# A change to a kernel

A Trainium2 kernel in raw Bass. Each change is traced through the code before it is run; then its result is given, and at the end why.

## The inputs

From the reference program:

~~~python
kernel_name = 'mk_adj_resnorm_d4_adj_r2_c7b944'
~~~

The reference program's inputs, by name, type and shape:

~~~text
x: float32 [4096, 128]
adj: float32 [4096, 4096]
L0_gnn_W_msg: float32 [128, 128]
L0_gnn_b_msg: float32 [128]
L0_gnn_W_ih: float32 [384, 128]
L0_gnn_W_hh: float32 [384, 128]
L0_gnn_b_ih: float32 [384]
L0_gnn_b_hh: float32 [384]
L1_gnn_embed: float32 [128, 128]
L1_gnn_layer: float32 [256, 128]
L1_gnn_embed_bias: float32 [128]
L1_gnn_layer_bias: float32 [128]
L2_gnn_H_v: float32 [128, 1]
L3_gnn_v_node_feats: float32 [4096, 128]
L3_gnn_uv_W1: float32 [128, 128]
L3_gnn_uv_b1: float32 [128]
L3_gnn_uv_W2: float32 [128, 128]
L3_gnn_uv_b2: float32 [128]
L3_gnn_uv_W3: float32 [128, 128]
L3_gnn_uv_b3: float32 [128]
L3_gnn_vu_W1: float32 [128, 128]
L3_gnn_vu_b1: float32 [128]
L3_gnn_vu_W2: float32 [128, 128]
L3_gnn_vu_b2: float32 [128]
L3_gnn_vu_W3: float32 [128, 128]
L3_gnn_vu_b3: float32 [128]
~~~

## The kernel

This version passes the check below. Lines that stand in the diff are not repeated here, as marked.

~~~python
import concourse.bass as bass
from concourse import mybir
from contextlib import ExitStack
FP32 = mybir.dt.float32
ALU = mybir.AluOpType
ACT = mybir.ActivationFunctionType
AX = mybir.AxisListType
N, F = 4096, 128
P = 128
TILES = N // P
BW = 512
BLOCKS = N // BW
QT = BW // P
CHUNKS = TILES // QT
NEG = -1e9
EPS = 1e-7
MAX_TANH = 1.0 - 1e-6
LN_EPS = 1e-5
SLOPE = 0.01
# ... lines 20 to 25 stand in the diff
class Steps:
    def __init__(self, engine, sem):
        self.engine, self.sem, self.n = engine, sem, 0
    def then(self, instruction):
        self.n += 1
        instruction.then_inc(self.sem, 1)
        self.engine.wait_ge(self.sem, self.n)
    def restart(self):
        self.engine.sem_clear(self.sem)
        self.n = 0
def small_before(layer, b):
# ... lines 37 to 43 stand in the diff
        def sem(name):
            return ctx.enter_context(nc.semaphore(name))
        ring = sb("ring", CHUNKS, QT, BW)
        nodes = [sb(f"nodes{i}", TILES, F) for i in range(4)]
        x_in, x_gru, lifted, top_part = nodes
        x_hyper, x_attn = x_gru, lifted
        rounds = [x_attn, x_in, x_gru, x_in, x_gru]
        written = [x_in, x_gru, x_in, x_gru, None]
        xT = sb("xT", N)
        w = sb("w", W_ALL, P)
        cols = sb("cols", C_ALL)
        bias_rz = sb("bias_rz", 2)
# ... lines 56 to 70 stand in the diff
        s_out = sb("s_out", 2 * QT)
        sc = sb("sc", 24, QT)
        acc = ctx.enter_context(nc.psum_tensor("acc", [P, 2, BW], FP32))
        epi = ctx.enter_context(nc.psum_tensor("epi", [P, 6, BW], FP32))
        e = [epi[:, i, :] for i in range(6)]
        adj_loaded = [sem(f"adj_loaded{c}") for c in range(CHUNKS)]
        adj_used = sem("adj_used")
        params_loaded = sem("params_loaded")
        feats_loaded = sem("feats_loaded")
        consts_ready = sem("consts_ready")
        bias_ready = sem("bias_ready")
        agg_copied = sem("agg_copied")
        mm_done = sem("mm_done")
        act_part = sem("act_part")
        dve_part = sem("dve_part")
        gate_lin = sem("gate_lin")
        gate_new = sem("gate_new")
        gate_rz = sem("gate_rz")
        ln_out = sem("ln_out")
        w_copied = sem("w_copied")
        top_copied = sem("top_copied")
# ... lines 92 to 104 stand in the diff
        block = ctx.enter_context(nc.Block())
        @block.sync
        def _(sp):
            sp.dma_start(w[:, :, :], weights).then_inc(params_loaded, 16)
            sp.dma_start(cols[:, :], columns).then_inc(params_loaded, 16)
            sp.dma_start(brow[:, :, :].rearrange("p r f -> p (r f)"),
                         rows.to_broadcast([P, R_ALL * F])).then_inc(params_loaded, 16)
            def load(g, b, c, first=False):
# ... lines 113 to 118 stand in the diff
                if c == 0:
                    sp.dma_start(x_in[:, QT:, :], x_nodes[:, QT:, :]).then_inc(feats_loaded, 16)
            sp.dma_start(xT[:, :], x_feats).then_inc(feats_loaded, 16)
# ... lines 122 to 128 stand in the diff
            steps = Steps(pool, pool_steps)
            steps.then(nc.gpsimd.memset(ident[:, :], 0.0))
            nc.gpsimd.affine_select(out=ident[:, :], in_=ident[:, :], compare_op=ALU.not_equal,
                                    fill=1.0, base=0, pattern=[[-1, P]],
                                    channel_multiplier=1).then_inc(consts_ready, 1)
            nc.gpsimd.memset(ones[:, :], 1.0).then_inc(consts_ready, 1)
            def store(b):
# ... lines 136 to 141 stand in the diff
        def _(pe):
            def mm(o, lhsT, rhs, start=True, stop=True):
                return nc.tensor.matmul(o, lhsT, rhs, start=start, stop=stop)
            def weight(k):
                return w[:, k, :]
            def gru_msg(b):
                pe.wait_ge(agg_copied, b + 1)
                mm(e[0][:, :], weight(W_MSG), aggT[:, :]).then_inc(mm_done, 1)
            def gru_gates(b):
                pe.wait_ge(act_part, b * 2 + 1)
                feats = xT[:, bass.ds(b * BW, BW)]
                for g in range(2):
                    mm(e[1 + g][:, :], weight(W_IH + g), t[0][:, :], stop=False)
                    mm(e[1 + g][:, :], weight(W_HH + g), feats, start=False)
                mm(e[3][:, :], weight(W_IH + 2), t[0][:, :])
                mm(e[4][:, :], weight(W_HH + 2), feats).then_inc(mm_done, 1)
            def to_nodes(dst, src, done):
                for q in range(QT):
                    last = nc.tensor.transpose(dst[:, q * P:(q + 1) * P],
                                               src[:, q * P:(q + 1) * P], ident[:, :])
                last.then_inc(done, 1)
            def gru_turn(b):
                pe.wait_ge(dve_part, b + 1)
                to_nodes(e[5], t[3], mm_done)
            def gru_turn_back(b):
                pe.wait_ge(ln_out, b + 1)
                to_nodes(e[0], t[4], mm_done)
            def gru_embed(b):
                pe.wait_ge(act_part, b * 2 + 2)
                for k, o in ((W_EMBED, e[1]), (W_TOP, e[2])):
                    for q in range(QT):
                        s = slice(q * P, (q + 1) * P)
                        last = mm(o[:, s], t[5][:, s], weight(k))
                last.then_inc(mm_done, 1)
            def hyper_out(b):
                pe.wait_ge(agg_copied, b + (BLOCKS + 1))
                for q in range(QT):
                    s = slice(q * P, (q + 1) * P)
                    mm(e[0][:, s], aggT[:, s], weight(W_BOT))
# ... lines 181 to 189 stand in the diff
                def first(b):
# ... lines 191 to 207 stand in the diff
                    slots[p][c](b)
            def aggregate(p, value, b, bank, before, first=False):
                g = b + p * BLOCKS
                for c in range(CHUNKS):
                    if p and first:
                        pe.wait_ge(nodes_ready, (p - 1) * BLOCKS + c + 1)
                    pe.wait_ge(adj_loaded[c], g * 16 + 16)
                    for q in range(QT):
                        j = c * QT + q
                        last = mm(acc[:, bank, :], value[:, j, :], ring[:, c, q, :],
                                  start=j == 0, stop=j == TILES - 1)
# ... lines 219 to 259 stand in the diff
        def _(act):
            def aggregated(p, b):
                act.wait_ge(adj_used, (b + p * BLOCKS) * CHUNKS + CHUNKS)
            def temps_free(p, b):
                if 0 < p < PASSES - 1:
                    act.wait_ge(nodes_ready, b + p * BLOCKS)
                elif not isinstance(b, int):
                    act.wait_ge(nodes_ready if p == 0 else out_ready, b)
            def small(layer, b, k, func):
                act.wait_ge(small_asked, small_before(layer, b) + k)
                nc.scalar.activation(s_out[:, :], s_in[:, :], func).then_inc(small_done, 1)
            def gru(b):
                aggregated(GRU, b)
                nc.scalar.activation(aggT[:, :], acc[:, b % 2, :], ACT.Copy).then_inc(agg_copied, 1)
                temps_free(GRU, b)
                act.wait_ge(mm_done, mm_before(GRU, b) + 1)
                nc.scalar.activation(t[0][:, :], e[0][:, :], ACT.Relu,
                                     bias=cols[:, C_MSG:C_MSG + 1]).then_inc(act_part, 1)
                act.wait_ge(mm_done, mm_before(GRU, b) + 2)
                for g in range(2):
                    last = nc.scalar.activation(t[1 + g][:, :], e[1 + g][:, :], ACT.Sigmoid,
                                                bias=bias_rz[:, g:g + 1])
                last.then_inc(gate_rz, 1)
                act.wait_ge(gate_lin, b + 1)
                nc.scalar.activation(t[3][:, :], t[1][:, :], ACT.Tanh,
                                     bias=cols[:, C_IH + 2:C_IH + 3]).then_inc(gate_new, 1)
                small(GRU, b, 1, ACT.Sqrt)
                act.wait_ge(ln_out, b + 1)
                nc.scalar.activation(x_gru[:, bass.ds(b * QT, QT), :].rearrange("p q f -> p (q f)"),
                                     t[4][:, :], ACT.Copy)
                act.wait_ge(mm_done, mm_before(GRU, b) + 4)
                nc.scalar.activation(t[5][:, :], e[0][:, :], ACT.Copy).then_inc(act_part, 1)
                act.wait_ge(mm_done, mm_before(GRU, b) + 5)
                nc.scalar.activation(t[0][:, :], e[1][:, :], ACT.Copy).then_inc(w_copied, 1)
                nc.scalar.activation(top_part[:, bass.ds(b * QT, QT), :].rearrange("p q f -> p (q f)"),
                                     e[2][:, :], ACT.Copy).then_inc(top_copied, 1)
                for k, func in enumerate((ACT.Sqrt, ACT.Ln, ACT.Tanh, ACT.Sqrt, ACT.Ln)):
                    small(GRU, b, k + 2, func)
            def hyper(b):
                aggregated(HYPER, b)
                nc.scalar.activation(aggT[:, :], acc[:, b % 2, :], ACT.Copy)
# ... lines 301 to 313 stand in the diff
                nc.scalar.activation(aggT[:, :], acc[:, b % 2, :], ACT.Copy).then_inc(agg_copied, 1)
                temps_free(p, b)
                for k in range(2):
                    act.wait_ge(mm_done, mm_before(p, b) + (k + 1))
                    c = (C_UV, C_VU)[r % 2] + k
                    nc.scalar.activation(t[2 + k][:, :], e[k][:, :], ACT.Identity,
                                         bias=cols[:, c:c + 1]).then_inc(hidden_lin, 1)
                if p == PASSES - 1:
                    small(p, b, 1, ACT.Sqrt)
            act.wait_ge(params_loaded, 48)
            act.wait_ge(bias_ready, 1)
            gru(0)
            with act.Fori(1, BLOCKS) as b:
# ... lines 327 to 335 stand in the diff
                    mlp(r, b)
            mlp(ROUNDS - 1, 0)
            with act.Fori(1, BLOCKS) as b:
                mlp(ROUNDS - 1, b)
        @block.vector
        def _(dve):
            v = nc.vector
            steps = Steps(dve, dve_steps)
            then = steps.then
            row = [sc[:, k, :] for k in range(24)]
            A, B, C, R, Q = row[:5]
            HALF = slice(0, QT)
            REST = slice(QT, 2 * QT)
            def at(buffer, b):
                return buffer[:, bass.ds(b * QT, QT), :]
            def tiles(x):
                return x[:, :].rearrange("p (q f) -> p q f", q=QT)
            def per_row(x):
                return x.unsqueeze(2).to_broadcast([P, QT, F])
            def per_feature(k):
                return brow[:, k, :].unsqueeze(1).to_broadcast([P, QT, F])
            def tt(o, a, b, op):
                return v.tensor_tensor(o, a, b, op)
            def ts(o, a, s1, s2, op0, op1=None):
                return v.tensor_scalar(o, a, s1, s2, op0, *([op1] if op1 is not None else []))
            def stt(o, a, s, b, op0, op1):
                return v.scalar_tensor_tensor(o, a, s, b, op0, op1)
            def ask(layer, b, k, instruction):
                instruction.then_inc(small_asked, 1)
                dve.wait_ge(small_done, small_before(layer, b) + k)
            def layernorm(y, o, layer, b, k, done):
                for q in range(QT):
                    last = v.bn_stats(stats[:, q, :], y[:, q, :])
                then(last)
                for q in range(QT):
                    last = v.bn_aggr(mv[:, q, :], stats[:, q, :])
                then(last)
                ask(layer, b, k, ts(s_in[:, HALF], mv[:, :, 1], LN_EPS, None, ALU.add))
                then(v.reciprocal(row[5], s_out[:, HALF]))
                for q in range(QT):
                    last = ts(o[:, q, :], y[:, q, :], mv[:, q, 0:1], row[5][:, q:q + 1],
                              ALU.subtract, ALU.mult)
                done(last)
            def atanh_over(n, o, layer, b, k):
                c, u, lg, small, sq, near = row[6:12]
                then(ts(c, n, MAX_TANH, None, ALU.min))
                ts(u, c, -1.0, 1.0, ALU.mult, ALU.add)
                then(tt(sq, c, c, ALU.mult))
                then(v.reciprocal(u, u))
                ask(layer, b, k, stt(s_in[:, HALF], c, 1.0, u, ALU.add, ALU.mult))
                then(ts(small, sq, 1 / 9, 1 / 7, ALU.mult, ALU.add))
                for term in (1 / 5, 1 / 3, 1.0):
                    then(tt(small, small, sq, ALU.mult))
                    then(ts(small, small, term, None, ALU.add))
                then(tt(small, small, c, ALU.mult))
                then(ts(lg, s_out[:, HALF], 0.5, None, ALU.mult))
                then(tt(small, small, lg, ALU.subtract))
                then(ts(near, c, 0.125, None, ALU.is_lt))
                then(tt(small, small, near, ALU.mult))
                then(tt(lg, lg, small, ALU.add))
                then(v.reciprocal(u, n))
                then(tt(o, lg, u, ALU.mult))
            def mobius(y, root, bias, layer, b, k):
                nu, th, x2, xy, den = row[12:17]
                then(tt(nu, C, root, ALU.mult))
                then(ts(nu, nu, EPS, None, ALU.max))
                ask(layer, b, k, v.tensor_copy(s_in[:, HALF], nu))
                then(v.reciprocal(nu, nu))
                then(tt(th, s_out[:, HALF], C, ALU.mult))
                then(tt(th, th, nu, ALU.mult))
                then(tt(x2, th, th, ALU.mult))
                then(tt(x2, x2, Q, ALU.mult))
                then(stt(xy, th, 2.0, R, ALU.mult, ALU.mult))
                then(ts(xy, xy, 1.0, None, ALU.add))
                then(stt(den, x2, bias_sq[:, bias:bias + 1], xy, ALU.mult, ALU.add))
                then(ts(den, den, EPS, None, ALU.max))
                then(v.reciprocal(den, den))
                then(ts(xy, xy, bias_sq[:, bias:bias + 1], None, ALU.add))
                then(tt(xy, xy, th, ALU.mult))
                then(tt(A, xy, den, ALU.mult))
                then(ts(x2, x2, -1.0, 1.0, ALU.mult, ALU.add))
                then(tt(B, x2, den, ALU.mult))
            def moved(y, o, scratch, bias):
                tt(tiles(o), tiles(y), per_row(A), ALU.mult)
                then(tt(tiles(scratch), per_feature(bias), per_row(B), ALU.mult))
                then(tt(o[:, :], o[:, :], scratch[:, :], ALU.add))
            def gru(b):
                feats = xT[:, bass.ds(b * BW, BW)]
                dve.wait_ge(gate_rz, b + 1)
                then(stt(t[1][:, :], e[4][:, :], cols[:, C_HH + 2:C_HH + 3], t[1][:, :],
                         ALU.add, ALU.mult))
                tt(t[1][:, :], t[1][:, :], e[3][:, :], ALU.add).then_inc(gate_lin, 1)
                dve.wait_ge(gate_new, b + 1)
                then(tt(t[1][:, :], feats, t[3][:, :], ALU.subtract))
                then(tt(t[1][:, :], t[1][:, :], t[2][:, :], ALU.mult))
                then(tt(t[1][:, :], t[1][:, :], t[3][:, :], ALU.add))
                tt(t[3][:, :], feats, t[1][:, :], ALU.add).then_inc(dve_part, 1)
                dve.wait_ge(mm_done, mm_before(GRU, b) + 3)
                layernorm(tiles(e[5]), tiles(t[4]), GRU, b, 1, lambda i: i.then_inc(ln_out, 1))
                dve.wait_ge(w_copied, b + 1)
                dve.wait_ge(ln_out, b + 1)
                tt(t[5][:, :], t[4][:, :], t[4][:, :], ALU.mult)
                tt(t[2][:, :], t[0][:, :], t[0][:, :], ALU.mult)
                then(tt(tiles(t[3]), tiles(t[0]), per_feature(R_EMBED), ALU.mult))
                v.tensor_reduce(s_in[:, HALF], tiles(t[5]), AX.X, ALU.add)
                v.tensor_reduce(R, tiles(t[3]), AX.X, ALU.add)
                then(v.tensor_reduce(Q, tiles(t[2]), AX.X, ALU.add))
                v.tensor_copy(x_sq[:, bass.ds(b * QT, QT)], s_in[:, HALF])
                ask(GRU, b, 2, v.tensor_copy(s_in[:, REST], Q))
                norm, root = row[17], row[18]
                ts(norm, s_out[:, HALF], EPS, None, ALU.max)
                then(v.tensor_copy(root, s_out[:, REST]))
                atanh_over(norm, C, GRU, b, 3)
                mobius(t[0], root, 0, GRU, b, 4)
                moved(t[0], t[1], t[2], R_EMBED)
                then(tt(t[2][:, :], t[1][:, :], t[1][:, :], ALU.mult))
                v.tensor_reduce(s_in[:, HALF], tiles(t[2]), AX.X, ALU.add).then_inc(small_asked, 1)
                dve.wait_ge(small_done, small_before(GRU, b) + 5)
                then(ts(norm, s_out[:, HALF], EPS, None, ALU.max))
                atanh_over(norm, C, GRU, b, 6)
                tt(at(lifted, b), tiles(t[1]), per_row(C), ALU.mult).then_inc(nodes_ready, 1)
            def hyper(b):
                dve.wait_ge(mm_done, mm_before(HYPER, b) + 1)
                qa, na, beta, root = row[17], row[18], row[19], row[20]
                v.tensor_copy(qa, e[1][:, 0:QT])
                ask(HYPER, b, 1, v.tensor_copy(s_in[:, HALF], e[1][:, 0:QT]))
                then(ts(na, s_out[:, HALF], EPS, None, ALU.max))
                ask(HYPER, b, 2, v.tensor_copy(s_in[:, HALF], na))
                then(v.reciprocal(na, na))
                then(tt(beta, s_out[:, HALF], na, ALU.mult))
                tt(tiles(t[0]), tiles(e[0]), per_row(beta), ALU.mult)
                then(tt(qa, qa, beta, ALU.mult))
                dve.wait_ge(top_copied, b + 1)
                tt(tiles(t[0]), tiles(t[0]), at(top_part, b), ALU.add)
                then(tt(qa, qa, beta, ALU.mult))
                tt(s_in[:, HALF], qa, x_sq[:, bass.ds(b * QT, QT)], ALU.add)
                tt(t[1][:, :], t[0][:, :], t[0][:, :], ALU.mult)
                then(tt(tiles(t[2]), tiles(t[0]), per_feature(R_LAYER), ALU.mult))
                v.tensor_reduce(R, tiles(t[2]), AX.X, ALU.add)
                then(v.tensor_reduce(Q, tiles(t[1]), AX.X, ALU.add))
                ask(HYPER, b, 3, v.tensor_copy(s_in[:, REST], Q))
                ts(na, s_out[:, HALF], EPS, None, ALU.max)
                then(v.tensor_copy(root, s_out[:, REST]))
                atanh_over(na, C, HYPER, b, 4)
                mobius(t[0], root, 1, HYPER, b, 5)
                moved(t[0], t[1], t[2], R_LAYER)
                then(tt(tiles(t[1]), tiles(t[1]), at(x_gru, b), ALU.add))
# ... lines 483 to 539 stand in the diff
                p = MLP0 + r
                for k in range(2):
                    dve.wait_ge(hidden_lin, 2 * b + (2 * r * BLOCKS + k + 1))
                    leaky(t[k][:, :], t[2 + k][:, :]).then_inc(dve_part, 1)
                dve.wait_ge(mm_done, mm_before(p, b) + 3)
                then(tt(tiles(t[4]), tiles(e[2]), per_feature((R_UV, R_VU)[r % 2]), ALU.add))
                if p < PASSES - 1:
                    leaky(at(written[r], b), tiles(t[4])).then_inc(nodes_ready, 1)
                else:
                    then(leaky(t[5][:, :], t[4][:, :]))
                    then(tt(tiles(t[5]), tiles(t[5]), at(x_attn, b), ALU.add))
                    layernorm(tiles(t[5]), at(top_part, b), p, b, 1,
                              lambda i: i.then_inc(out_ready, 1))
            dve.wait_ge(params_loaded, 48)
            v.tensor_tensor(bias_rz[:, :], cols[:, C_IH:C_IH + 2], cols[:, C_HH:C_HH + 2], ALU.add)
            v.memset(s_in[:, :], 1.0)
            for k, r in enumerate((R_EMBED, R_LAYER)):
                then(tt(t[k][:, 0:F], brow[:, r, :], brow[:, r, :], ALU.mult))
                last = v.tensor_reduce(bias_sq[:, k:k + 1], t[k][:, 0:F], AX.X, ALU.add)
            last.then_inc(bias_ready, 1)
            dve.wait_ge(bias_ready, 1)
            dve.wait_ge(feats_loaded, 48)
            with dve.Fori(0, BLOCKS) as b:
                steps.restart()
                gru(b)
# ... lines 565 to 582 stand in the diff
                    steps.restart()
                    mlp(r, b)
def kernel(x, adj, L0_gnn_W_msg, L0_gnn_b_msg, L0_gnn_W_ih, L0_gnn_W_hh, L0_gnn_b_ih, L0_gnn_b_hh,
           L1_gnn_embed, L1_gnn_layer, L1_gnn_embed_bias, L1_gnn_layer_bias, L2_gnn_H_v,
           L3_gnn_v_node_feats, L3_gnn_uv_W1, L3_gnn_uv_b1, L3_gnn_uv_W2, L3_gnn_uv_b2,
           L3_gnn_uv_W3, L3_gnn_uv_b3, L3_gnn_vu_W1, L3_gnn_vu_b1, L3_gnn_vu_W2, L3_gnn_vu_b2,
           L3_gnn_vu_W3, L3_gnn_vu_b3):
    import numpy as np
    import concourse.bacc as bacc
    from concourse.bass_utils import run_bass_kernel_spmd
# ... lines 593 to 598 stand in the diff
         a(L1_gnn_layer)[:F], a(L1_gnn_layer)[F:], a(L3_gnn_uv_W1), a(L3_gnn_uv_W2),
         a(L3_gnn_uv_W3), a(L3_gnn_vu_W1), a(L3_gnn_vu_W2), a(L3_gnn_vu_W3)], axis=1)
    columns = np.stack(
        [a(L0_gnn_b_msg), *a(L0_gnn_b_ih).reshape(3, F), *a(L0_gnn_b_hh).reshape(3, F),
         a(L3_gnn_uv_b1), a(L3_gnn_uv_b2), a(L3_gnn_vu_b1), a(L3_gnn_vu_b2)], axis=1)
# ... lines 604 to 610 stand in the diff
    nc = bacc.Bacc("TRN2", target_bir_lowering=False, num_devices=1)
    args = [nc.dram_tensor(k, v.shape, FP32, kind="ExternalInput").ap() for k, v in arrays.items()]
    args.append(nc.dram_tensor("out", (P, TILES, F), FP32, kind="ExternalOutput").ap())
    build(nc, *args)
    r = run_bass_kernel_spmd(nc, [arrays], core_ids=[0])
    return np.ascontiguousarray(np.asarray(r.results[0]["out"]).transpose(1, 0, 2)).reshape(N, F)
~~~

## The check

Each version is built for the chip and then run in the instruction-level simulator with its race detector on. The run must end, and the outputs must be finite and agree with the reference within bounds. A version can fail by a data race, a semaphore race, a deadlock, NaN or inf, wrong values, a read of memory that it has not written, or a refusal by the build. The simulator fills memory that was never written with NaN and refuses most reads of bytes that still belong to an earlier tile.

## Change 1, to the kernel above

~~~diff
--- before.py
+++ after.py
@@ -20,6 +20,9 @@
 GRU, HYPER, ATTN, MLP0, ROUNDS = 0, 1, 2, 3, 5
 PASSES = MLP0 + ROUNDS
 SMALL = {GRU: 6, HYPER: 6, ATTN: 1}
+GROUPS, TURN_BUFS = TILES // QT, 4
+HALF_ROW = N // 2
+LOWEST = -3.0e38
 (W_MSG, W_IH, W_HH, W_EMBED, W_TOP, W_BOT, W_UV, W_VU, W_ALL) = (0, 1, 4, 7, 8, 9, 10, 13, 16)
 (C_MSG, C_IH, C_HH, C_UV, C_VU, C_ALL) = (0, 1, 4, 7, 9, 11)
 R_EMBED, R_LAYER, R_HV, R_UV, R_VU, R_ALL = range(6)
@@ -37,7 +40,7 @@
     at = {GRU: 0, HYPER: SMALL[GRU] * BLOCKS, ATTN: (SMALL[GRU] + SMALL[HYPER]) * BLOCKS,
           PASSES - 1: (SMALL[GRU] + SMALL[HYPER] + SMALL[ATTN]) * BLOCKS}[layer]
     return b * SMALL.get(layer, 1) + at
-def build(nc, adj, x_nodes, x_feats, weights, columns, rows, out):
+def build(nc, adj, adj_rows, x_nodes, x_feats, weights, columns, rows, out):
     with ExitStack() as ctx:
         def sb(name, *shape):
             return ctx.enter_context(nc.sbuf_tensor(name, [P, *shape], FP32))
@@ -56,15 +59,18 @@
         brow = sb("brow", R_ALL, F)
         ident = sb("ident", P)
         ones = sb("ones", P)
-        score = sb("score", TILES)
         x_sq = sb("x_sq", TILES)
         bias_sq = sb("bias_sq", 2)
         aggT = sb("aggT", BW)
         sqT = sb("sqT", BW)
         t = [sb(f"t{i}", BW) for i in range(6)]
-        big = sb("big", QT, BW)
-        valid = sb("valid", 2, BW)
-        mx = sb("mx", QT, BW)
+        score_row = xT
+        mask = sb("mask", HALF_ROW)
+        turned = [sb(f"turned{i}", BW) for i in range(TURN_BUFS)]
+        half_max = sb("half_max", 2)
+        row_max = sb("row_max", 2, QT)
+        minus_max = sb("minus_max", QT)
+        half_sum = sb("half_sum", 2, 2, QT)
         stats = sb("stats", QT, 6)
         mv = sb("mv", QT, 2)
         s_in = sb("s_in", 2 * QT)
@@ -92,13 +98,15 @@
         small_asked, small_done = sem("small_asked"), sem("small_done")
         nodes_ready = sem("nodes_ready")
         hidden_lin = sem("hidden_lin")
-        max_ready, max_turned = sem("max_ready"), sem("max_turned")
-        maxcol_ready, maxrow_ready = sem("maxcol_ready"), sem("maxrow_ready")
-        shifted = sem("shifted")
+        score_ready = sem("score_ready")
+        scaled = sem("scaled")
+        logits_ready = sem("logits_ready")
         probs_ready = sem("probs_ready")
+        probs_turned = sem("probs_turned")
+        turn_copied = sem("turn_copied")
         out_ready, out_stored = sem("out_ready"), sem("out_stored")
         dve_steps, pool_steps = sem("dve_steps"), sem("pool_steps")
-        SLOTS = {GRU: 5, HYPER: 1, ATTN: 1}
+        SLOTS = {GRU: 5, HYPER: 2, ATTN: 0}
         def mm_before(p, b):
             per = [SLOTS.get(k, 3) for k in range(PASSES)]
             return b * per[p] + sum(per[:p]) * BLOCKS
@@ -113,6 +121,10 @@
                 if not first:
                     sp.wait_ge(adj_used, (g - 1) * CHUNKS + c + 1)
                 sp.dma_start(ring[:, c, :, :], adj[b, c]).then_inc(adj_loaded[c], 16)
+            def load_rows(g, b, c):
+                sp.wait_ge(adj_used, (g - 1) * CHUNKS + c + 1)
+                sp.dma_start(ring[:, c, :, :].rearrange("p q w -> p (q w)"),
+                             adj_rows[b, c // 2, :, c % 2, :]).then_inc(adj_loaded[c], 16)
             sp.dma_start(x_in[:, 0:QT, :], x_nodes[:, 0:QT, :]).then_inc(feats_loaded, 16)
             for c in range(CHUNKS):
                 load(0, 0, c, first=True)
@@ -122,7 +134,7 @@
             for p in range(PASSES):
                 with sp.Fori(0 if p else 1, BLOCKS) as b:
                     for c in range(CHUNKS):
-                        load(b + p * BLOCKS, b, c)
+                        (load_rows if p == ATTN else load)(b + p * BLOCKS, b, c)
             sp.wait_ge(out_stored, 16 * BLOCKS)
         @block.gpsimd
         def _(pool):
@@ -136,6 +148,13 @@
                 pool.wait_ge(out_ready, b + 1)
                 nc.gpsimd.dma_start(out[:, bass.ds(b * QT, QT), :],
                                     top_part[:, bass.ds(b * QT, QT), :]).then_inc(out_stored, 16)
+            pool.wait_ge(score_ready, BLOCKS)
+            with pool.Fori(0, BLOCKS) as b:
+                for k in range(QT):
+                    pool.wait_ge(adj_loaded[2 * k + 1], b * 16 + (ATTN * BLOCKS + 1) * 16)
+                    half = ring[:, 2 * k + 1, :, :].rearrange("p q w -> p (q w)")
+                    nc.gpsimd.tensor_tensor(half, half, score_row[:, HALF_ROW:],
+                                            ALU.mult).then_inc(scaled, 1)
             with pool.Fori(0, BLOCKS) as b:
                 store(b)
         @block.tensor
@@ -181,9 +200,9 @@
                 for q in range(QT):
                     last = mm(e[1][:, q:q + 1], sqT[:, q * P:(q + 1) * P], ones[:, 0:1])
                 last.then_inc(mm_done, 1)
-            def attn_turn(b):
-                pe.wait_ge(agg_copied, b + (ATTN * BLOCKS + 1))
-                to_nodes(e[4], t[0], mm_done)
+            def hyper_score(b):
+                pe.wait_ge(dve_part, b + (BLOCKS + 1))
+                to_nodes(e[2], t[4], mm_done)
             def mlp_slots(r):
                 k = (W_UV, W_VU)[r % 2]
                 n = r * BLOCKS
@@ -191,17 +210,17 @@
                     pe.wait_ge(agg_copied, b + (MLP0 * BLOCKS + n + 1))
                     mm(e[0][:, :], weight(k), aggT[:, :]).then_inc(mm_done, 1)
                 def second(b):
-                    pe.wait_ge(dve_part, 2 * b + (BLOCKS + 2 * n + 1))
+                    pe.wait_ge(dve_part, 2 * b + (2 * BLOCKS + 2 * n + 1))
                     mm(e[1][:, :], weight(k + 1), t[0][:, :]).then_inc(mm_done, 1)
                 def third(b):
-                    pe.wait_ge(dve_part, 2 * b + (BLOCKS + 2 * n + 2))
+                    pe.wait_ge(dve_part, 2 * b + (2 * BLOCKS + 2 * n + 2))
                     for q in range(QT):
                         s = slice(q * P, (q + 1) * P)
                         last = mm(e[2][:, s], t[1][:, s], weight(k + 2))
                     last.then_inc(mm_done, 1)
                 return {0: first, 2: second, 4: third}
             slots = [{0: gru_msg, 1: gru_gates, 3: gru_turn, 5: gru_turn_back, 6: gru_embed},
-                     {0: hyper_out}, {1: attn_turn}]
+                     {0: hyper_out, 6: hyper_score}, {}]
             slots += [mlp_slots(r) for r in range(ROUNDS)]
             def run_slot(p, b, c):
                 if c in slots[p]:
@@ -219,41 +238,55 @@
                     last.then_inc(adj_used, 1)
                     if before:
                         run_slot(*before, c)
-            def attend(b, bank, before):
-                pe.wait_ge(max_ready, b + 1)
-                to_nodes(e[2], mx[:, 0, :], max_turned)
-                pe.wait_ge(maxcol_ready, b + 1)
-                to_nodes(e[3], t[1], maxrow_ready)
-                for c in range(CHUNKS):
-                    pe.wait_ge(probs_ready, b * CHUNKS + (c + 1))
+            def attend(b, bank):
+                def turn(k, g):
+                    n = k * GROUPS + g
+                    if g % (GROUPS // 2) == 0:
+                        pe.wait_ge(probs_ready, b * (2 * QT) + (2 * k + 2 * g // GROUPS + 1))
+                    if not (first and n < TURN_BUFS):
+                        pe.wait_ge(turn_copied, b * (QT * GROUPS) + (n - TURN_BUFS + 1))
+                    row = ring[:, 2 * k:2 * k + 2, :, :].rearrange("p c q w -> p (c q w)")
                     for q in range(QT):
-                        j = c * QT + q
-                        flags = dict(start=j == 0, stop=j == TILES - 1)
-                        mm(acc[:, bank, :], x_hyper[:, j, :], ring[:, c, q, :], **flags)
-                        last = mm(e[bank][:, :], ones[:, :], ring[:, c, q, :], **flags)
-                    last.then_inc(adj_used, 1)
-                    if before:
-                        run_slot(*before, c)
+                        j = g * QT + q
+                        last = nc.tensor.transpose(e[g % TURN_BUFS][:, q * P:(q + 1) * P],
+                                                   row[:, j * P:(j + 1) * P], ident[:, :])
+                    last.then_inc(probs_turned, 1)
+                def aggregate_group(k, g):
+                    n = k * GROUPS + g
+                    pe.wait_ge(turn_copied, b * (QT * GROUPS) + (n + 1))
+                    for q in range(QT):
+                        j = g * QT + q
+                        last = mm(acc[:, bank, k * P:(k + 1) * P],
+                                  turned[g % TURN_BUFS][:, q * P:(q + 1) * P],
+                                  x_hyper[:, j, :], start=j == 0, stop=j == TILES - 1)
+                    if g % (GROUPS // 2) == GROUPS // 2 - 1:
+                        last.then_inc(adj_used, 1)
+                first = isinstance(b, int) and b == 0
+                every = [(k, g) for k in range(QT) for g in range(GROUPS)]
+                for n, (k, g) in enumerate(every):
+                    turn(k, g)
+                    if n:
+                        aggregate_group(*every[n - 1])
+                aggregate_group(*every[-1])
             pe.wait_ge(params_loaded, 48)
             pe.wait_ge(consts_ready, 2)
             pe.wait_ge(feats_loaded, 48)
             for p in range(PASSES):
                 value = [x_in, lifted, x_hyper, *rounds][p]
-                def one(b, bank, before, first=False):
-                    if p == ATTN:
-                        attend(b, bank, before)
-                    else:
-                        aggregate(p, value, b, bank, before, first)
                 if p == ATTN:
                     for c in range(CHUNKS):
                         run_slot(HYPER, BLOCKS - 1, c)
-                    one(0, 0, None)
-                else:
-                    one(0, 0, (p - 1, BLOCKS - 1) if p else None, first=True)
+                    attend(0, 0)
+                    with pe.Fori(0, (BLOCKS - 2) // 2) as i:
+                        for k in (1, 2):
+                            attend(i * 2 + k, k % 2)
+                    attend(BLOCKS - 1, (BLOCKS - 1) % 2)
+                    continue
+                aggregate(p, value, 0, 0, (p - 1, BLOCKS - 1) if p else None, first=True)
                 with pe.Fori(0, (BLOCKS - 2) // 2) as i:
                     for k in (1, 2):
-                        one(i * 2 + k, k % 2, (p, i * 2 + (k - 1)))
-                one(BLOCKS - 1, (BLOCKS - 1) % 2, (p, BLOCKS - 2))
+                        aggregate(p, value, i * 2 + k, k % 2, (p, i * 2 + (k - 1)))
+                aggregate(p, value, BLOCKS - 1, (BLOCKS - 1) % 2, (p, BLOCKS - 2))
             for c in range(CHUNKS):
                 run_slot(PASSES - 1, BLOCKS - 1, c)
         @block.scalar
@@ -301,13 +334,26 @@
                 nc.scalar.activation(sqT[:, :], acc[:, b % 2, :], ACT.Square).then_inc(agg_copied, 1)
                 for k, func in enumerate((ACT.Sqrt, ACT.Tanh, ACT.Sqrt, ACT.Ln, ACT.Tanh, ACT.Sqrt)):
                     small(HYPER, b, k + 1, func)
-            def attn(b, before=None):
-                for c in range(CHUNKS):
-                    act.wait_ge(shifted, b * CHUNKS + (c + 1))
-                    nc.scalar.activation(ring[:, c, :, :], ring[:, c, :, :],
-                                         ACT.Exp).then_inc(probs_ready, 1)
-                    if c == 4 and before is not None:
-                        small(ATTN, before, 1, ACT.Sqrt)
+                act.wait_ge(mm_done, mm_before(HYPER, b) + 2)
+                nc.scalar.activation(score_row[:, bass.ds(b * BW, BW)], e[2][:, :],
+                                     ACT.Copy).then_inc(score_ready, 1)
+            def exponentials(b, k, h):
+                b, k = (b + 1, 0) if k == QT else (b, k)
+                act.wait_ge(logits_ready, b * QT + (k + 1))
+                half = ring[:, 2 * k + h, :, :].rearrange("p q w -> p (q w)")
+                nc.scalar.activation(half, half, ACT.Exp, bias=minus_max[:, k:k + 1],
+                                     accum_out=half_sum[:, b % 2, h, k:k + 1])\
+                    .then_inc(probs_ready, 1)
+            def attn(b, last=False):
+                for k in range(QT):
+                    for g in range(GROUPS):
+                        act.wait_ge(probs_turned, (b * QT + k) * GROUPS + (g + 1))
+                        nc.scalar.activation(turned[g % TURN_BUFS][:, :], e[g % TURN_BUFS][:, :],
+                                             ACT.Copy).then_inc(turn_copied, 1)
+                        if g in (1, 5) and not (last and k == QT - 1):
+                            exponentials(b, k + 1, g // (GROUPS // 2))
+                    if k == 1 and not (isinstance(b, int) and b == 0):
+                        small(ATTN, b - 1, 1, ACT.Sqrt)
             def mlp(r, b):
                 p = MLP0 + r
                 aggregated(p, b)
@@ -327,9 +373,12 @@
                 gru(b)
             with act.Fori(0, BLOCKS) as b:
                 hyper(b)
+            for h in range(2):
+                exponentials(0, 0, h)
             attn(0)
-            with act.Fori(1, BLOCKS) as b:
-                attn(b, b - 1)
+            with act.Fori(1, BLOCKS - 1) as b:
+                attn(b)
+            attn(BLOCKS - 1, last=True)
             small(ATTN, BLOCKS - 1, 1, ACT.Sqrt)
             for r in range(ROUNDS - 1):
                 with act.Fori(0, BLOCKS) as b:
@@ -483,57 +532,40 @@
                 layernorm(tiles(t[1]), tiles(t[2]), HYPER, b, 6, then)
                 v.tensor_copy(at(x_hyper, b), tiles(t[2]))
                 then(tt(tiles(t[3]), tiles(t[2]), per_feature(R_HV), ALU.mult))
-                v.tensor_reduce(score[:, bass.ds(b * QT, QT)], tiles(t[3]), AX.X,
-                                ALU.add).then_inc(nodes_ready, 1)
-            def logits(b, c):
-                dve.wait_ge(adj_loaded[c], b * 16 + (ATTN * BLOCKS + 1) * 16)
-                chunk = ring[:, c, :, :]
-                then(ts(big[:, :, :], chunk, 0.0, NEG, ALU.is_equal, ALU.mult))
-                for q in range(QT):
-                    j = c * QT + q
-                    last = stt(ring[:, c, q, :], ring[:, c, q, :], score[:, j:j + 1], big[:, q, :],
-                               ALU.mult, ALU.add)
-                then(last)
-                if c == 0:
-                    then(v.tensor_copy(mx[:, :, :], chunk))
-                else:
-                    then(tt(mx[:, :, :], mx[:, :, :], chunk, ALU.max))
-            def maxima(b):
-                then(tt(mx[:, 0:2, :], mx[:, 0:2, :], mx[:, 2:4, :], ALU.max))
-                tt(mx[:, 0, :], mx[:, 0, :], mx[:, 1, :], ALU.max).then_inc(max_ready, 1)
-                dve.wait_ge(max_turned, b + 1)
-                then(v.tensor_reduce(row[0], tiles(e[2]), AX.X, ALU.max))
-                v.tensor_copy(tiles(t[1]), per_row(row[0])).then_inc(maxcol_ready, 1)
-                dve.wait_ge(maxrow_ready, b + 1)
-                then(ts(valid[:, b % 2, :], e[3][:, :], NEG, None, ALU.is_gt))
-            def shift(b, c):
-                tt(ring[:, c, :, :], ring[:, c, :, :],
-                   e[3][:, :].unsqueeze(1).to_broadcast([P, QT, BW]),
-                   ALU.subtract).then_inc(shifted, 1)
-            def attended(b):
+                then(v.tensor_reduce(row[0], tiles(t[3]), AX.X, ALU.add))
+                v.tensor_copy(tiles(t[4]), per_row(row[0])).then_inc(dve_part, 1)
+            def logits(b, k):
+                for h in range(2):
+                    dve.wait_ge(adj_loaded[2 * k + h], b * 16 + (ATTN * BLOCKS + 1) * 16)
+                    half = ring[:, 2 * k + h, :, :].rearrange("p q w -> p (q w)")
+                    if h == 1:
+                        dve.wait_ge(scaled, b * QT + (k + 1))
+                    then(ts(mask[:, :], half, 0.0, NEG, ALU.is_equal, ALU.mult))
+                    if h == 0:
+                        then(tt(half, half, score_row[:, 0:HALF_ROW], ALU.mult))
+                    then(v.tensor_tensor_reduce(
+                        out=half, in0=half, in1=mask[:, :], scale=1.0, scalar=LOWEST,
+                        op0=ALU.add, op1=ALU.max, accum_out=half_max[:, h:h + 1]))
+                then(tt(row_max[:, b % 2, k:k + 1], half_max[:, 0:1], half_max[:, 1:2], ALU.max))
+                ts(minus_max[:, k:k + 1], row_max[:, b % 2, k:k + 1], -1.0, None,
+                   ALU.mult).then_inc(logits_ready, 1)
+            def attn_norm(b):
                 dve.wait_ge(adj_used, b * CHUNKS + (ATTN * BLOCKS + 1) * CHUNKS)
-                then(v.reciprocal(t[2][:, :], epi[:, b % 2, :]))
-                then(tt(t[2][:, :], t[2][:, :], valid[:, b % 2, :], ALU.mult))
-                tt(t[0][:, :], acc[:, b % 2, :], t[2][:, :], ALU.mult).then_inc(agg_copied, 1)
-            def attn_norm(b):
-                dve.wait_ge(mm_done, mm_before(ATTN, b) + 1)
-                then(tt(tiles(t[3]), tiles(e[4]), at(x_hyper, b), ALU.add))
+                total, neighbours = row[17], row[18]
+                then(tt(total, half_sum[:, b % 2, 0, :], half_sum[:, b % 2, 1, :], ALU.add))
+                ts(neighbours, row_max[:, b % 2, :], NEG, None, ALU.is_gt)
+                then(v.reciprocal(total, total))
+                then(tt(total, total, neighbours, ALU.mult))
+                then(tt(tiles(t[3]), tiles(acc[:, b % 2, :]), per_row(total), ALU.mult))
+                tt(tiles(t[3]), tiles(t[3]), at(x_hyper, b), ALU.add).then_inc(agg_copied, 1)
+                dve.wait_ge(agg_copied, b + (ATTN * BLOCKS + 1))
                 layernorm(tiles(t[3]), at(x_attn, b), ATTN, b, 1,
                           lambda i: i.then_inc(nodes_ready, 1))
-            def attn(b, before=None, after=None):
-                for c in range(CHUNKS):
-                    shift(b, c)
-                    if before is not None:
-                        if c == 1:
-                            attended(before)
-                        if c == 4:
-                            attn_norm(before)
-                    if after is not None and c >= 3:
-                        logits(after, c - 3)
-                if after is not None:
-                    for c in range(CHUNKS - 3, CHUNKS):
-                        logits(after, c)
-                    maxima(after)
+            def attn(b, before=None):
+                for k in range(QT):
+                    logits(b, k)
+                    if k == 2 and before is not None:
+                        attn_norm(before)
             def leaky(o, x):
                 return stt(o, x, SLOPE, x, ALU.mult, ALU.max)
             def mlp(r, b):
@@ -565,18 +597,13 @@
             with dve.Fori(0, BLOCKS) as b:
                 steps.restart()
                 hyper(b)
-            dve.wait_ge(nodes_ready, (HYPER + 1) * BLOCKS)
+            dve.wait_ge(score_ready, BLOCKS)
             steps.restart()
-            for c in range(CHUNKS):
-                logits(0, c)
-            maxima(0)
-            attn(0, after=1)
-            with dve.Fori(1, BLOCKS - 1) as b:
+            attn(0)
+            with dve.Fori(1, BLOCKS) as b:
                 steps.restart()
-                attn(b, b - 1, b + 1)
+                attn(b, b - 1)
             steps.restart()
-            attn(BLOCKS - 1, BLOCKS - 2)
-            attended(BLOCKS - 1)
             attn_norm(BLOCKS - 1)
             for r in range(ROUNDS):
                 with dve.Fori(0, BLOCKS) as b:
@@ -593,6 +620,7 @@
     def a(v):
         return np.asarray(v)
     adj_blocks = a(adj).reshape(BLOCKS, BW, CHUNKS, QT, P).transpose(0, 2, 4, 3, 1)
+    adj_rows = a(adj).reshape(BLOCKS, QT, P, 2, HALF_ROW)
     xs = a(x)
     weights = np.concatenate(
         [a(L0_gnn_W_msg).T, a(L0_gnn_W_ih).T, a(L0_gnn_W_hh).T, a(L1_gnn_embed),
@@ -604,7 +632,7 @@
     rows = np.concatenate([a(L1_gnn_embed_bias), a(L1_gnn_layer_bias), a(L2_gnn_H_v)[:, 0],
                            a(L3_gnn_uv_b3), a(L3_gnn_vu_b3)])[None, :]
     arrays = {
-        "adj": adj_blocks, "x_nodes": xs.reshape(TILES, P, F).transpose(1, 0, 2),
+        "adj": adj_blocks, "adj_rows": adj_rows, "x_nodes": xs.reshape(TILES, P, F).transpose(1, 0, 2),
         "x_feats": xs.T, "weights": weights.reshape(F, W_ALL, P), "columns": columns, "rows": rows,
     }
     arrays = {f"in_{k}": np.ascontiguousarray(v) for k, v in arrays.items()}
~~~

### Trace

1. The hunks in order.
 - Constants: `GROUPS`=8, `TURN_BUFS`=4, `HALF_ROW`=2048, `LOWEST`.
 - `build` takes `adj_rows`.
 - SBUF: `score`, `big`, `valid`, `mx` go; `mask`, `turned[0..3]` and small columns come; `score_row` aliases `xT`.
 - Semaphores: the max/shift ones go; `score_ready`, `scaled`, `logits_ready`, `probs_turned`, `turn_copied` come. `SLOTS` becomes HYPER 2, ATTN 0.
 - SP: `load_rows` fills `ring` in the ATTN pass.
 - Pool: multiplies the odd half rows by `score_row`.
 - PE: `hyper_score` into e[2]; MLP waits on `dve_part` move by BLOCKS; `attend` transposes through e[0..3] and aggregates into `acc`.
 - ACT: score copy into `score_row`, exponentials with row sums, PSUM copies into `turned`.
 - DVE: the end of `hyper`, `logits`, `attn_norm` and the ATTN driver.
 - Host: `adj_rows` array.

2. Space. Per partition 8192+4096+8192+128 bytes leave, and 8192+4×2048 plus under 200 bytes come, so SBUF use shrinks. PSUM is unchanged. `adj_rows` is (8,4,128,2,2048); `adj_rows[b, c // 2, :, c % 2, :]` is [128,2048], matching a ring chunk of 4×512. The dictionary order agrees with the `build` arguments.

3. Does the score copy overwrite `xT` while GRU still reads it? `gru_gates(7)` runs on PE during the first HYPER aggregate, before `hyper_score(0)` in the next one. DVE reads `feats` in `gru(7)` before `hyper(0)`, whose last copy raises `dve_part` to 9. PE waits `b + (BLOCKS + 1)`, and ACT then waits `mm_before(HYPER, b) + 2`. That chain closes it.

4. Counts on `mm_done`: GRU contributes 40. HYPER block b gives 40+2b+1 from `hyper_out` and 40+2b+2 from `hyper_score`. ATTN gives none, so MLP0 starts from 56, as `sum(per[:p]) * BLOCKS` says. `dve_part` reaches 8 in GRU and 16 in HYPER; `second` for r=0, b=0 waits 17. These agree. DVE rewrites t[4] for block b+1 only after `mm_before(HYPER, b+1) + 1`, which PE raises after transposing block b.

5. `ring` in ATTN. The load of g=16+b waits `(g - 1) * CHUNKS + c + 1`. `attend` increments `adj_used` at g=3 and g=7 for each k: eight per block, with chunk 2k+h released after its transposes. Pool and DVE wait `b * 16 + 272`; the load completing at g=16 brings exactly 272. For odd halves DVE also waits `scaled` at 4b+k+1. Both wait `score_ready` of 8 first. No unordered pair appears.

6. Transpose buffers. For b=0, n=0..3 PE skips `turn_copied`; earlier readers of e[0..3] finished before `score_ready` 8, which leads through `logits_ready` to `probs_ready` 1. At n=4 the wait is 1; for b=1, n=0 it is 32−4+1=29, the copy of n=28, same bank. ACT overwrites `turned[n % 4]` after `probs_turned` n+1, and PE issues turn n after aggregating n−2, later than n−4. The Trainium skill's PSUM page says TensorE writes land in issue order, so this is safe. `probs_ready` waits 8b+2k+1 at g=0 and one more at g=4, matching one increment per half.

7. `acc` and cyclic waits in ATTN. `acc` bank b%2 is reused by `attend(b)` after exponentials of b, which follow `attn(b-1)` on DVE, where `attn_norm(b-2)` read it. The four k column ranges run one after another, so clearing bits with `start` loses no open sum; the PSUM page of the Trainium skill says bits, not data, are cleared. ACT's `small(ATTN, b - 1, ...)` after k=1 needs DVE's `attn_norm(b-1)` after `logits(b, 2)`, which needs loads released by block b−1 and Pool's `scaled` behind those loads. At k=3 ACT waits for `logits(b+1, 0)`, whose chunks 0 and 1 were released at k=0. The pass ends without a cycle.

8. The removed increment. The old `hyper` ended with `v.tensor_reduce(score...` and `ALU.add).then_inc(nodes_ready, 1)`. The new ending is `then(v.tensor_reduce(row[0], ...))` and `v.tensor_copy(tiles(t[4]), per_row(row[0])).then_inc(dve_part, 1)`. Which waits relied on the eight `nodes_ready` counts of HYPER?
 - Increments now: `gru` 8 (`tt(at(lifted, b), ...)`), `hyper` 0, `attn_norm` 8 (`lambda i: i.then_inc(nodes_ready, 1)`, called once for blocks 0..6 in the loop and once for 7). The total is 16 before any MLP block.
 - PE's `aggregate` is unchanged: `if p and first: pe.wait_ge(nodes_ready, (p - 1) * BLOCKS + c + 1)`. For HYPER, p=1: 1..8, met by GRU. ATTN uses `attend`, with no such wait. For MLP0, p=3, c=0: 2×8+1=17.
 - ACT's `temps_free(3, 0)` also needs `nodes_ready` of 24.

9. Could another increment bring 17? ACT's replacement goes to `score_ready`; Pool raises only `scaled`, its constants and `out_stored`; the only other `nodes_ready` increment is in `mlp`, after `leaky(at(written[r], b), ...)`. That first needs `hidden_lin`, which ACT raises after `aggregated(3, 0)`, i.e. `adj_used` of 24×8+8=200. PE produces `adj_used` of 193 only after passing the 17 wait. So the wait depends on itself. The whole end of `hyper` is in the diff, so no omitted line holds a replacement.

10. State at the stop: `nodes_ready` 16, PE at 17; ACT at `adj_used` 200; DVE at `hidden_lin` 1; SP at a later ring load; Pool at `out_ready` 1. No engine can move.

11. Earlier faults. `half_sum` is indexed by b%2 and read after `adj_used` of the whole block; `minus_max[:, k]` is rewritten only after a ring reload that follows its Exp; `mask` and `half_max` are ordered by `then`. Pool's operands are all SBUF. The in-place reduce reads and writes the same elements, and each value used later is first written. Nothing certain comes before step 8.

12. Weighing: ATTN itself is consistently ordered, but dropping HYPER's `nodes_ready` increments while leaving the pass-indexed thresholds makes the first MLP aggregate wait for 17 with only 16 available, on every schedule. The forecast is a deadlock.

Verdict before the run: it deadlocks (chance of passing: 3 in 100).

### Result

The version deadlocked.

~~~text
DeadlockException: Deadlock detected!
simulate(): machine quiescent with 6 timeline(s) still parked — deadlock:
  Core 0: DVE waits for ACT, ACT waits for PE, PE waits for DVE.
  The program has branches, so an instruction said to be still to come may never run.
  Core 0: DVE is stuck at I-5460 (TensorScalarPtr, kernel.py:411): hidden_lin (Sem126) is 0 and must be >= 1. ACT I-4579 (Activation, kernel.py:365) would add 1, but comes 3 instructions after I-5809, where ACT is stuck; 11 more instructions would add to it.
  Core 0: ACT is stuck at I-5809 (FusedRegOps, just before kernel.py:360): adj_used (Sem108) is 192 and must be >= 200. PE I-2787 (Matmult, kernel.py:163) would add 1, but comes 4 instructions after I-2783, where PE is stuck; 159 more instructions would add to it.
  Core 0: PE is stuck at I-2783 (EventSemaphore, just before kernel.py:163): nodes_ready (Sem125) is 16 and must be >= 17. DVE I-5480 (TensorScalarPtr, kernel.py:411) would add 1, but comes 6 instructions after I-5460, where DVE is stuck; 3 more instructions would add to it.
  Core 0: SP is stuck at I-5706 (FusedRegOps, just before kernel.py:123): adj_used (Sem108) is 192 and must be >= 193. PE I-2787 (Matmult, kernel.py:163) would add 1, but comes 4 instructions after I-2783, where PE is stuck; 159 more instructions would add to it.
  Core 0: PL is stuck at I-5752 (FusedRegOps, just before kernel.py:149): out_ready (Sem133) is 0 and must be >= 1. DVE I-5659 (TensorScalarPtr, kernel.py:409) would add 1, but comes 82 instructions after I-5460, where DVE is stuck.
~~~

## Trying a fix

Steps 8 and 9 found this fault: PE's `nodes_ready` is 16 and must be >= 17, which holds back `adj_used` (192 of 200) and `hidden_lin` (0 of 1). A repair must restore one `nodes_ready` increment per HYPER block; the `x_hyper` copy is free to carry it.

~~~diff
--- before.py
+++ after.py
@@ -531,5 +531,5 @@
                 then(tt(tiles(t[1]), tiles(t[1]), at(x_gru, b), ALU.add))
                 layernorm(tiles(t[1]), tiles(t[2]), HYPER, b, 6, then)
-                v.tensor_copy(at(x_hyper, b), tiles(t[2]))
+                v.tensor_copy(at(x_hyper, b), tiles(t[2])).then_inc(nodes_ready, 1)
                 then(tt(tiles(t[3]), tiles(t[2]), per_feature(R_HV), ALU.mult))
                 then(v.tensor_reduce(row[0], tiles(t[3]), AX.X, ALU.add))
~~~

`nodes_ready` now reaches 8, 16 and 24 after GRU, HYPER and ATTN, so PE's waits 17 to 24 and ACT's wait for 24 each meet the matching `attn_norm`, and later MLP thresholds line up again. All its increments stay on DVE in program order, and no memory is added. `dve_part` at 16, `agg_copied` at 24 and `mm_done` at 56 already fit the MLP passes. The remaining risk is a value fault or race in MLP that the stop hid; it looks small. Chance of passing: 89 in 100.

The patched version passed the check.

The patched version passes, which confirms that the missing counts caused the deadlock and the check found no second fault in the MLP passes behind it; it was not run on a chip. The patch cures the fault and adds no wait. The statement before the patch that a repair "must restore one `nodes_ready` increment" is too strong: lowering the later thresholds in `aggregate` and `temps_free` by `BLOCKS` would also fit the counts, with more edits.

## Why change 1 failed

A wait on a count needs that many increments that do not depend on the wait; the rule comes from the code. Before the change, the `score` reduce at the end of `hyper` carried `.then_inc(nodes_ready, 1)`, so each pass except the last, which raises `out_ready` instead, added `BLOCKS`.

A chip would hang too: the count is short on every schedule, and the Trainium skill's page on debugging hangs lists unsatisfiable semaphore waits as a cause.

The trace in hindsight. Step 8 decided it and holds: 8+0+8 = 16 against 2×8+1 = 17. Step 9 holds too and excluded another source. Step 10's parked state matches the message for PE, ACT, DVE, SP and Pool.

The first result settles that the build accepted the kernel and that the ATTN pass ran to its end, which supports steps 5 to 7 on the absence of a cycle there. That run gave no output for the attention values to be judged by; the patched version did, and its outputs agreed with the reference within bounds. No deciding step rested on a left-out line.

To carry over. When a rewrite replaces or removes an instruction that carries a semaphore increment, list that increment and re-add the total for every later wait on that semaphore, including waits outside the diff.
